# A change to a kernel

A Trainium2 kernel in Tile for eight cores. Each change is traced through the code before it is run; then its result is given, and at the end why.

## The inputs

From the reference program:

~~~python
kernel_name = 'mk_conv_seq_d2_conv_nchw256_cc1be4'
~~~

The reference program's inputs, by name, type and shape, before any split over the cores:

~~~text
x: bfloat16 [32, 256, 32, 32]
L0_conv_Wg: bfloat16 [128, 256]
L0_conv_bg: bfloat16 [128]
L0_conv_Wth: bfloat16 [128, 256]
L0_conv_bth: bfloat16 [128]
L0_conv_Wph: bfloat16 [128, 256]
L0_conv_bph: bfloat16 [128]
L0_conv_Ww: bfloat16 [256, 128]
L0_conv_bw: bfloat16 [256]
L0_conv_gamma: bfloat16 [256]
L0_conv_beta: bfloat16 [256]
L1_conv_weights: bfloat16 [256, 256, 3, 3]
L1_conv_gamma: bfloat16 [256]
L1_conv_beta: bfloat16 [256]
~~~

## The kernel

This version passes the check below. Parts that the changes do not touch are left out, as marked.

~~~python
import math
import ml_dtypes
import numpy as np
from concourse import bass, mybir
from concourse.libnrt import (
    PhysicalAddress,
    get_dma_mask_from_physical,
    logical_to_physical_core_id,
)
BF16 = mybir.dt.bfloat16
F16 = mybir.dt.float16
F32 = mybir.dt.float32
AF = mybir.ActivationFunctionType
ALU = mybir.AluOpType
ET = mybir.EngineType
AX = mybir.AxisListType
GROUPS = [list(range(8))]
J = 4
HW = 1024
PW = 34
EPS = 1e-5
G = 4
DIRECT = 2
NPIX = 32 * HW
O_X = 0
O_U = 16384
O_YP = 28672
O_ZZ = 36864
O_REC = 53248
O_P = 36864
O_TH = 69632
O_PH = 73728
O_G = 77824
O_YN = 84064
O_SGN = 90112
O_HS = 99328
O_UP = 108544
O_RAW = 117760
O_A = 127232
O_WY = 136576
O_V = 153664
O_YC = 153664
O_ZERO = 157760
def input_shard_spec():
    return {"x": (("core_a", "core_b", "hbm"), None, None, None)}
def kernel(tc, ins, outs):
# ... lines 47 to 51 left out
    with (
        tc.sbuf_pool(name="misc", bufs=1) as misc,
        tc.sbuf_pool(name="main", bufs=1) as main,
    ):
        xall = main.tile([128, J, 2, HW], BF16, name="x", offset=O_X)
        xt = [xall[:, j] for j in range(J)]
        wsm = misc.tile([128, 3, 256], BF16, name="wsm")
        ww = misc.tile([128, 2, 128], BF16, name="ww")
        identb = misc.tile([128, 128], BF16, name="identb")
        identh = misc.tile([128, 128], F16, name="identh")
        vecb = misc.tile([128, 16], BF16, name="vecb")
        vec = misc.tile([128, 16], F32, name="vec")
        raw = [main.tile([128, 2304], BF16, name=f"raw{h}", offset=O_RAW + h * 4608) for h in range(2)]
        def xview(j):
            return x_in[j].rearrange("(k p) h w -> p k (h w)", p=128)
        nc.scalar.dma_start(out=identb[:], in_=identb_d[:, :])
        for i, n in enumerate(("L0_conv_Wth", "L0_conv_Wph")):
            nc.scalar.dma_start(out=wsm[:, i, :], in_=ins[n][:, :])
        for k in range(2):
            nc.sync.dma_start(out=xt[0][:, k, :], in_=xview(0)[:, k, :])
        nc.sync.dma_start(out=wsm[:, 2, :], in_=ins["L0_conv_Wg"][:, :])
        with nc.allow_non_contiguous_dma("small vectors"):
            nc.gpsimd.dma_start(out=vecb[:, 0:1], in_=ins["L0_conv_bth"].rearrange("(p o) -> p o", o=1))
        nc.scalar.dma_start(out=ww[:], in_=ins["L0_conv_Ww"].rearrange("(k p) c -> p k c", p=128))
        nc.sync.dma_start(out=xt[1], in_=xview(1))
        wv = ins["L1_conv_weights"].rearrange("(k p) i a b -> k p (i a b)", p=128)
        for h in range(2):
            nc.sync.dma_start(out=raw[h][:], in_=wv[h])
        nc.sync.dma_start(out=xt[2], in_=xview(2))
        nc.sync.dma_start(out=xt[3], in_=xview(3))
        with nc.allow_non_contiguous_dma("small vectors"):
            for c, n in ((4, "L0_conv_gamma"), (6, "L0_conv_beta")):
                nc.sync.dma_start(out=vecb[:, c : c + 2], in_=ins[n].rearrange("(k p) -> p k", p=128))
            for c, n in ((8, "L1_conv_gamma"), (12, "L1_conv_beta")):
                for half in range(2):
                    nc.sync.dma_start(
                        out=vecb[half * 64 : half * 64 + 64, c : c + 4], in_=ins[n].rearrange("(g p) -> p g", p=64)
                    )
        nc.vector.tensor_copy(identh[:], identb[:])
        mhalf = misc.tile([128, 2], F32, name="mhalf")
        nc.gpsimd.memset(mhalf[:], -0.5)
        st1 = misc.tile([128, 2, 9, 6], F32, name="st1")
        mv1 = misc.tile([128, 2, 2], F32, name="mv1")
        rcv1 = misc.tile([128, 8, 4], F32, name="rcv1")
        gl1 = misc.tile([128, 2, 2], F32, name="gl1")
        s1 = misc.tile([128, 2], F32, name="s1")
        t1 = misc.tile([128, 2], F32, name="t1")
        tmp1 = misc.tile([128, 2], F32, name="tmp1")
        nm1 = misc.tile([128, 2], F32, name="nm1")
        asum = misc.tile([128, 2], F32, name="asum")
        asp = misc.tile([128, 2, 2], F32, name="asp")
        asg = misc.tile([128, 4], F32, name="asg")
        en = misc.tile([128, 4], F32, name="en")
        acc = misc.tile([128, G, 15], F32, name="acc")
        nc.gpsimd.memset(acc[:], 0.0)
        rsall = misc.tile([128, J, 8, 1], F32, name="rsall")
        inr = misc.tile([128, 2], F32, name="inr")
        inrb = misc.tile([128, 2], BF16, name="inrb")
        ones = misc.tile([128, 1], BF16, name="ones")
        flag = misc.tile([1, 1], mybir.dt.int32, name="flag")
        nc.gpsimd.memset(ones[:], 1.0)
        W1 = misc.tile([128, 2, 3, 64], BF16, name="W1")
        wT = misc.tile([128, 6, 128], BF16, name="wT")
        wwT = misc.tile([128, 2, 128], BF16, name="wwT")
        wyall = main.tile([128, J, 2, HW], F16, name="wy", offset=O_WY)
        wy = [wyall[:, j] for j in range(J)]
        U = main.tile([128, 2, 12, 256], BF16, name="U", offset=O_U)
        sgn = [main.tile([128, 9, 256], BF16, name=f"sgn{h}", offset=O_SGN + h * 4608) for h in range(2)]
        up = [main.tile([128, 2, 3, 256], BF16, name=f"up{h}", offset=O_UP + h * 3072) for h in range(2)]
        e02 = main.tile([128, 2, 3, 256], BF16, name="e02", offset=O_UP + 6144)
        def sign_weights(h, part):
            isl = slice(part * 128, part * 128 + 128)
            nc.scalar.activation(
                sgn[h][:, :, isl].rearrange("p t i -> p i t"),
                raw[h][:].rearrange("p (i t) -> p i t", t=9)[:, isl], AF.Sign,
            )
        def abs_weights(h, part):
            nc.vector.tensor_reduce(
                asp[:, h, part : part + 1], raw[h][:, part * 1152 : part * 1152 + 1152], AX.X, ALU.add,
                apply_absolute_value=True,
            )
            if part == 1:
                nc.vector.tensor_tensor(asum[:, h : h + 1], asp[:, h, 0:1], asp[:, h, 1:2], ALU.add)
        def prep_weights(h):
            nc.gpsimd.tensor_tensor(e02[:, h], sgn[h][:, 0:3], sgn[h][:, 6:9], ALU.add)
            nc.gpsimd.tensor_tensor(up[h][:, 0], e02[:, h], sgn[h][:, 3:6], ALU.add)
            nc.gpsimd.tensor_tensor(up[h][:, 1], e02[:, h], sgn[h][:, 3:6], ALU.subtract)
        def utrans(ps_tile, h, k, grp, eng):
            pt = ps_tile()
            for e in range(6):
                kk, kx = grp * 2 + e // 3, e % 3
                isl = slice(k * 128, (k + 1) * 128)
                if kk == 0:
                    src = sgn[h][:, kx, isl]
                elif kk == 3:
                    src = sgn[h][:, 6 + kx, isl]
                else:
                    src = up[h][:, kk - 1, kx, isl]
                nc.tensor.transpose(pt[:, e * 128 : (e + 1) * 128], src, identb[:])
            if eng is not None:
                evacuate_u(pt, h, k, grp, eng)
        def evacuate_u(pt, h, k, grp, eng):
            for half in range(2):
                e = grp * 6 + half * 3
                dst = U[:, k, e : e + 3, h * 128 : (h + 1) * 128]
                srcp = pt[:, half * 384 : half * 384 + 384].rearrange("p (e o) -> p e o", o=128)
                sc = 0.5 if half != grp else 1.0
                if eng == "v":
                    nc.vector.tensor_scalar_mul(dst, srcp, sc)
                else:
                    nc.scalar.activation(dst, srcp, AF.Copy, scale=sc)
        def w1trans(ps_tile):
            pt = ps_tile(BF16, 1024)
            for k in range(2):
                for kx in range(3):
                    e = k * 3 + kx
                    nc.tensor.transpose(
                        pt[:, e * 64 : e * 64 + 64], sgn[0][0:64, 3 + kx, k * 128 : (k + 1) * 128], identb[0:64, 0:64]
                    )
            nc.vector.tensor_copy(W1[:].rearrange("p a b c -> p (a b c)"), pt[:, :384])
        with tc.psum_pool(name="psA", bufs=1) as psA:
            def mm(dtype=F32, n=512):
                return psA.tile([128, n], dtype, name="mm", tag="mm", bufs=4)
            zero = main.tile([128, 512], BF16, name="zero", offset=O_ZERO)
            nc.vector.memset(zero[:], 0.0)
            def warm(n):
                ps = mm()
                for _ in range(n):
                    nc.tensor.matmul(ps[:], zero[:, :128], zero[:], start=True, stop=True)
            th, ph, gT, P, yn = {}, {}, {}, {}, {}
            def wtrans():
                pw = mm(BF16, 1024)
                for i in range(3):
                    for k in range(2):
                        q = i * 2 + k
                        nc.tensor.transpose(
                            pw[:, q * 128 : (q + 1) * 128], wsm[:, i, k * 128 : (k + 1) * 128], identb[:]
                        )
                nc.vector.tensor_copy(wT[:].rearrange("p a b -> p (a b)"), pw[:, :768])
            def wwtrans():
                pw = mm(BF16, 1024)
                for k in range(2):
                    nc.tensor.transpose(pw[:, k * 128 : (k + 1) * 128], ww[:, k, :], identb[:])
                nc.vector.tensor_copy(wwT[:].rearrange("p a b -> p (a b)"), pw[:, :256])
            pending = []
            def later(evacuate, wait=True):
                if wait:
                    pending.append(evacuate)
                else:
                    evacuate()
            def project(j, wi, n):
                d = ph if wi else th
                if n == 0:
                    o = (O_PH if wi else O_TH) + j % 2 * 2048
                    d[j] = main.tile([128, HW], F16, name=f"{'ph' if wi else 'th'}{j}", offset=o)
                ps = mm()
                for k in range(2):
                    nc.tensor.matmul(
                        ps[:], wT[:, wi * 2 + k, :], xt[j][:, k, n * 512 : (n + 1) * 512],
                        start=(k == 0), stop=(k == 1),
                    )
                dsl = d[j][:, n * 512 : (n + 1) * 512]
                if wi == 0 and j != 1 and j + n != 1:
                    later(lambda: nc.scalar.activation(dsl, ps[:], AF.Identity, bias=vec[:, 0:1]), j > 1)
                elif wi == 0:
                    nc.vector.tensor_scalar_add(dsl, ps[:], vec[:, 0:1])
                else:
                    nc.vector.tensor_copy(dsl, ps[:])
            def project_g(j, q):
                if q == 0:
                    gT[j] = main.tile([128, 8, 129], F16, name=f"g{j}", offset=O_G + j % 3 * 2080)
                    nc.gpsimd.memset(gT[j][:, :, 128:129], 1.0)
                ps = mm()
                for t in range(4):
                    m = q * 4 + t
                    for k in range(2):
                        nc.tensor.matmul(
                            ps[:, t * 128 : (t + 1) * 128], xt[j][:, k, m * 128 : (m + 1) * 128], wT[:, 4 + k, :],
                            start=(k == 0), stop=(k == 1),
                        )
# ... lines 232 to 234 left out
            def qkv(j):
                return [
                    lambda: project(j, 1, 0), lambda: project(j, 0, 0), lambda: project(j, 0, 1),
                    lambda: project(j, 1, 1), lambda: project_g(j, 0), lambda: project_g(j, 1),
                ]
            def ftile(j, m):
                if m == 0:
                    P[j] = main.tile([128, 8, HW], F16, name=f"P{j}", offset=O_P + (j % 2) * 16384)
                ps = psA.tile([128, HW], F32, name="f", tag="f", bufs=2)
                for n in range(2):
                    nc.tensor.matmul(
                        ps[:, n * 512 : (n + 1) * 512], ph[j][:, m * 128 : (m + 1) * 128],
                        th[j][:, n * 512 : (n + 1) * 512], start=True, stop=True,
                    )
                nc.scalar.activation(P[j][:, m, :], ps[:], AF.Exp)
            ypsum = {}
            def ytile(j, t):
                if t == 0:
                    yn[j] = main.tile([128, 8, 128], F16, name=f"yn{j}", offset=O_YN + (j % 2) * 2048)
# ... lines 254 to 274 left out
            def ytrans(j, n, tiles=range(4), eng="v"):
                a, b = tiles[0] * 128, tiles[-1] * 128 + 128
                pt = mm(F16, 1024)
                for t in tiles:
                    nc.tensor.transpose(pt[:, t * 128 : (t + 1) * 128], yn[j][:, n * 4 + t, :], identh[:])
                if tiles[0] == 0:
                    yc[j, n] = main.tile([128, 512], F16, name=f"yc{j}{n}", offset=O_YC + (j * 2 + n) % 4 * 1024)
                if eng == "v":
                    nc.vector.tensor_copy(yc[j, n][:, a:b], pt[:, a:b])
                else:
                    nc.scalar.copy(yc[j, n][:, a:b], pt[:, a:b])
            def wyout(j, n):
                for h in range(2):
                    ps = mm()
                    nc.tensor.matmul(ps[:], wwT[:, h, :], yc[j, n][:], start=True, stop=True)
                    nc.vector.bn_stats(st1[:, h, j * 2 + n, :], ps[:])
                    later(lambda h=h, ps=ps: nc.scalar.copy(wy[j][:, h, n * 512 : (n + 1) * 512], ps[:]))
            def fbank(dtype=F32, n=HW):
                return psA.tile([128, n], dtype, name="f", tag="f", bufs=2)
# ... lines 294 to 300 left out
                def stats(h):
                    nc.vector.bn_stats(st1[:, h, slot, :], part[h])
                    if w == 512:
                        nc.scalar.copy(wy[j][:, h, n * 512 : n * 512 + 512], part[h])
                    elif h == 1:
                        nc.scalar.copy(
                            wy[j][:, :, n * 512 + a : n * 512 + b], ps[0].rearrange("p (h c) -> p h c", h=2))
                return lambda: stats(0), lambda: stats(1)
            def in_range():
                r = rsall[:].rearrange("p a b c -> p (a b c)")
                junk = misc.tile([128, J * 8], BF16, name="junk")
                nc.vector.tensor_scalar(
                    junk[:], r, 1.0 / 60000.0, 0.0, ALU.is_ge, ALU.add, accum_out=inr[:, 0:1])
                nc.vector.tensor_scalar(
                    junk[:], r, 1.0 / 64.0, 0.0, ALU.is_le, ALU.add, accum_out=inr[:, 1:2])
            def count_flag(ps):
                for c in range(2):
                    nc.tensor.matmul(ps[0:1, 0:1], inrb[:, c : c + 1], ones[:], start=(c == 0), stop=(c == 1))
            def set_flag(ps):
                nc.vector.tensor_scalar(flag[:], ps[0:1, 0:1], float(2 * 128 * J * 8), None, ALU.not_equal)
            def shift1(k):
                nc.vector.scalar_tensor_tensor(
                    t1[:, k : k + 1], nm1[:, k : k + 1], s1[:, k : k + 1], vec[:, 6 + k : 7 + k], ALU.mult, ALU.add
                )
            def local_stats():
                for h in range(2):
                    nc.vector.bn_aggr(mv1[:, h, :], st1[:, h, :, :].rearrange("p a b -> p (a b)"))
                nc.vector.tensor_tensor(tmp1[:], mv1[:, :, 0], mv1[:, :, 0], ALU.mult)
                nc.vector.tensor_tensor(mv1[:, :, 1], tmp1[:], mv1[:, :, 1], ALU.add)
            def unsafe():
                return nc.values_load(flag[:], min_val=0, max_val=1) != 0
            def safe_attention(scratch, scores):
                o = 158784
                thf = main.tile([128, HW], F32, name="thf", offset=o)
                phf = main.tile([128, HW], F32, name="phf", offset=o + 4096)
                Ps = main.tile([128, HW], F16, name="Ps", offset=o + 8192)
                PT = main.tile([128, 8, 128], F16, name="PT", offset=o + 10240)
                gs = main.tile([128, 8, 128], F16, name="gs", offset=o + 12288)
                ys = main.tile([128, HW], F16, name="ys", offset=o + 14336)
                ycs = main.tile([128, 512], F16, name="ycs", offset=o + 16384)
                xs = main.tile([128, 2, HW], BF16, name="xs", offset=o + 17408)
                tht = main.tile([128, 128], F32, name="tht", offset=o + 21504)
                mx = misc.tile([128, 3], F32, name="mx")
# ... lines 344 to 349 left out
                with tc.For_i(0, J) as j:
# ... lines 351 to 389 left out
                    for n in range(2):
                        for t in range(4):
                            q = n * 4 + t
                            nc.tensor.transpose(
                                p0h[:, t * 128 : (t + 1) * 128], ys[:, q * 128 : (q + 1) * 128], identh[:]
                            )
                        nc.vector.tensor_copy(ycs[:], p0h[:, :512])
                        for h in range(2):
                            nc.tensor.matmul(p1, wwT[:, h, :], ycs[:], start=True, stop=True)
                            nc.vector.bn_stats(stf[:, h, bass.ds(j * 12 + n * 6, 6)], p1)
                            if n == 1:
# ... lines 401 to 403 left out
            with tc.manual_schedule(engines={ET.PE, ET.Activation, ET.DVE}):
# ... lines 405 to 412 left out
                for m in range(8):
                    ftile(0, m)
                    for piece in fill[: 2 if m < 2 else 1]:
                        piece()
                    fill = fill[2 if m < 2 else 1 :]
                abs_weights(0, 0)
                assert not fill
                for j in range(J - 1):
                    fill = {t: [] for t in range(8)}
# ... lines 422 to 461 left out
                ytile(j, 5)
                ytrans(j, 0, eng="s")
                ytile(j, 6)
                ytile(j, 7)
                ytrans(j, 1, (0, 1), eng="s")
                late = wyout_late(j, 0, 0, 512)
                in_range()
                u0 = mm(BF16, 1024)
                utrans(lambda: u0, 1, 0, 0, None)
                ytrans(j, 1, (2, 3), eng="s")
                evacuate_u(u0, 1, 0, 0, "s")
                for piece in late:
# ... lines 474 to 491 left out
                idle = mm()
                nc.tensor.matmul(idle[:], zero[:, :128], zero[:], start=True, stop=True)
                with tc.If(unsafe(), preferred_fallthrough_block=False):
                    safe_attention(scratch, scores)
# ... lines 496 to 498 left out
                for _ in range(11):
                    nc.tensor.matmul(idle[:], zero[:, :128], zero[:], start=True, stop=True)
            nc.vector.tensor_copy(vec[:, 4:16], vecb[:, 4:16])
            nc.vector.tensor_scalar_mul(vec[:, 4:6], vec[:, 4:6], math.sqrt(8.0))
            nc.vector.tensor_scalar_mul(vec[:, 8:12], vec[:, 8:12], math.sqrt(NPIX))
            with tc.collective(replica_groups=GROUPS, shared_outs=[rcv1[:]], sems=48) as cc:
                inc = cc.remote_dma_broadcast_einops(
                    rcv1[:], mv1[:].rearrange("p a b -> p (a b)"), remote_sem=cc.sems[0], repeat="R p f -> S p R f"
                )
                cc.wait_inc(cc.sems[0], inc, acquire=[rcv1[:]])
            with nc.allow_non_contiguous_dma("small vectors"):
                for half in range(2):
                    for q in range(2):
                        nc.sync.dma_start(
                            out=asg[half * 64 : half * 64 + 64, q::2], in_=asum[q * 64 : q * 64 + 64, :]
                        )
            nc.gpsimd.tensor_scalar_mul(asg[:], asg[:], 1.0 / (2304.0 * math.sqrt(EPS * NPIX)))
            nc.gpsimd.tensor_tensor(asg[:], asg[:], asg[:], ALU.mult)
            with tc.manual_schedule(engines={ET.DVE}):
                nc.vector.tensor_reduce(
                    gl1[:].rearrange("p a b -> p (a b)"), rcv1[:].rearrange("p r f -> p f r"), AX.X, ALU.add
                )
                nc.vector.scalar_tensor_tensor(
                    tmp1[:], gl1[:, :, 0], -0.125, gl1[:, :, 0], ALU.mult, ALU.mult
                )
                nc.vector.tensor_tensor(tmp1[:], tmp1[:], gl1[:, :, 1], ALU.add)
                nc.vector.tensor_scalar(tmp1[:], tmp1[:], 0.0, 8.0 * EPS, ALU.max, ALU.add)
                nc.gpsimd.tensor_tensor(tmp1[:], tmp1[:], mhalf[:], ALU.pow)
                nc.vector.tensor_scalar_mul(nm1[:], gl1[:, :, 0], -0.125)
                nc.vector.tensor_copy(wwT[0:1, 0, 0:1], identb[0:1, 0:1])
                nc.vector.tensor_tensor(s1[:], tmp1[:], vec[:, 4:6], ALU.mult)
                shift1(0)
        V = {}
        at = {}
        for j in range(J):
            for k in range(2):
                o = (O_A if j < 2 else O_RAW) + (j % 2 * 2 + k) * 2336
                at[j, k] = main.tile([128, PW * PW], BF16, name=f"a{j}{k}", offset=o)
                nc.gpsimd.memset(at[j, k][:], 0.0)
        rec = main.tile([128, 12, 7, 512], BF16, name="rec", offset=O_REC)
        zz = main.tile([128, G, J, 512], BF16, name="zz", offset=O_ZZ)
        with tc.psum_pool(name="psB", bufs=1) as psB:
            def bank():
                return psB.tile([128, 512], F32, name="M", tag="M", bufs=8)
            def aview(j, k):
                return at[j, k][:].rearrange("p (h w) -> p h w", w=PW)
            vt = {}
            def normalise(j, k):
                slot = (j * 2 + k) % 3
                if slot == 2:
                    vt[j, k] = misc.tile([128, HW], F16, name="vt", tag="vt", bufs=1)
                else:
                    o = O_YP + 4096 + slot * 2048
                    vt[j, k] = main.tile([128, HW], F16, name=f"vt{j}{k}", offset=o)
                if (j, k) == (0, 0):
                    nc.vector.tensor_scalar(
                        vt[j, k][:, :512], wy[j][:, k, :512], s1[:, 0:1], t1[:, 0:1], ALU.mult, ALU.add)
                    nc.scalar.activation(
                        vt[j, k][:, 512:], wy[j][:, k, 512:], AF.Identity, bias=t1[:, 0:1], scale=s1[:, 0:1])
                else:
                    nc.vector.tensor_scalar(
                        vt[j, k][:], wy[j][:, k, :], s1[:, k : k + 1], t1[:, k : k + 1], ALU.mult, ALU.add)
            def residual(j, k):
                av = aview(j, k)
                pieces = 2 if (j, k) == (0, 0) else 1
                rows = 32 // pieces
                for p in range(pieces):
                    csl = slice(p * rows * 32, (p + 1) * rows * 32)
                    z = xt[j][:, k, csl]
                    nc.vector.tensor_tensor(z, vt[j, k][:, csl], z, ALU.add)
                    nc.scalar.activation(
                        av[:, 1 + p * rows : 1 + (p + 1) * rows, 1:33], z.rearrange("p (h w) -> p h w", w=32), AF.Sign)
                for half in range(2):
                    for q in range(2):
                        nc.sync.dma_start(
                            out=zz[half * 64 : half * 64 + 64, k * 2 + q, j, :],
                            in_=xt[j][q * 64 : q * 64 + 64, k, half * 512 : half * 512 + 512],
                        )
            def wino_in(j, k, parts=range(4)):
                if k == 0 and 1 in parts:
                    V[j] = main.tile([128, 2, 4, 16, PW], BF16, name=f"V{j}", offset=O_V + j * 8704)
                a = aview(j, k)
                d = [a[:, i : i + 31 : 2, :] for i in range(4)]
                ops = (
                    (1, nc.vector, d[1], d[2], ALU.add), (2, nc.vector, d[2], d[1], ALU.subtract),
                    (0, nc.vector, d[0], d[2], ALU.subtract), (3, nc.gpsimd, d[1], d[3], ALU.subtract),
                )
                for c, eng, p, q, op in ops:
                    if c in parts:
                        eng.tensor_tensor(V[j][:, k, c], p, q, op)
            def ypt(g, j):
                return main.tile([128, 512], F16, name=f"yp{g}{j}", offset=O_YP + (g % 2) * 4096 + j * 1024)
            yp = {}
            def conv_direct(g, j):
                assert g == 0
                ps = bank()
                i = 0
                for k in range(2):
                    a = aview(j, k)
                    for ky in range(3):
                        for kx in range(3):
                            w = W1[:, k, kx, :] if ky == 1 else U[:, k, (9 if ky else 0) + kx, 0:64]
                            for half in range(2):
                                nc.tensor.matmul(
                                    ps[half * 64 : half * 64 + 64, :], w,
                                    a[:, half * 16 + ky : half * 16 + ky + 16, kx : kx + 32],
                                    start=(i == 0), stop=(i == 17), tile_position=(0, 64 * half),
                                )
                            i += 1
                y = yp[g, j] = ypt(g, j)
                nc.scalar.activation(y[:], ps[:], AF.Copy, accum_out=acc[:, g, 2 * j : 2 * j + 1])
                sq = misc.tile([128, 512], F16, name="sq", tag="sq", bufs=1)
                nc.scalar.activation(sq[:], ps[:], AF.Square, accum_out=acc[:, g, 8 + j : 9 + j])
            M, c1 = {}, {}
            def conv_pe(g, j):
                for pair in ((1, 2), (0, 3)):
                    ps = bank()
                    for o, kk in enumerate(pair):
                        M[g, j, kk] = ps[:, o * 256 : o * 256 + 256]
                        i = 0
                        for k in range(2):
                            for kx in range(3):
                                for half in range(2):
                                    nc.tensor.matmul(
                                        ps[half * 64 : half * 64 + 64, o * 256 : o * 256 + 256],
                                        U[:, k, kk * 3 + kx, g * 64 : g * 64 + 64],
                                        V[j][:, k, kk, half * 8 : half * 8 + 8, kx : kx + 32],
                                        start=(i == 0), stop=(i == 5), tile_position=(0, 64 * half),
                                    )
                                i += 1
                    if pair == (1, 2):
                        c1[g, j] = misc.tile([128, 512], F16, name="c1", tag="c1", bufs=3)
                        nc.scalar.copy(c1[g, j][:], ps[:])
            def conv_out(g, j):
                c = c1[g, j]
                ca = misc.tile([128, 512], F16, name="ca", tag="ca", bufs=1)
                y = yp[g, j] = ypt(g, j)
                yv = y[:].rearrange("p (t r w) -> p t r w", r=2, w=32)
                def r8(ap):
                    return ap.rearrange("p (t w) -> p t w", w=32)
                nc.vector.tensor_tensor(ca[:, :256], c[:, :256], c[:, 256:], ALU.add)
                nc.vector.tensor_tensor(ca[:, 256:], c[:, :256], c[:, 256:], ALU.subtract)
                nc.vector.scalar_tensor_tensor(
                    yv[:, :, 0, :], r8(ca[:, :256]), 0.0, r8(M[g, j, 0]), ALU.add, ALU.add,
                    accum_out=acc[:, g, 2 * j : 2 * j + 1],
                )
                nc.vector.scalar_tensor_tensor(
                    yv[:, :, 1, :], r8(ca[:, 256:]), 0.0, r8(M[g, j, 3]), ALU.add, ALU.subtract,
                    accum_out=acc[:, g, 2 * j + 1 : 2 * j + 2],
                )
                if j == J - 1:
                    sqv = misc.tile([128, 8, 32], F16, name="sqv", tag="sqv", bufs=1)
                    nc.vector.scalar_tensor_tensor(
                        sqv[:], yv[:, :, 1, :], 1.0, yv[:, :, 1, :], ALU.mult, ALU.mult, accum_out=acc[:, g, 14:15])
                    sq = misc.tile([128, 256], F16, name="sq", tag="sqh", bufs=1)
                    nc.scalar.activation(
                        sq[:].rearrange("p (t w) -> p t w", w=32), yv[:, :, 0, :], AF.Square,
                        accum_out=acc[:, g, 8 + j : 9 + j])
                else:
                    sq = misc.tile([128, 512], F16, name="sq", tag="sq", bufs=1)
                    nc.scalar.activation(sq[:], y[:], AF.Square, accum_out=acc[:, g, 8 + j : 9 + j])
            phase = tc.manual_schedule(engines={ET.PE, ET.Activation, ET.DVE, ET.Pool})
            phase.__enter__()
            halves = [(j, k) for j in range(J) for k in range(2)]
            normalise(0, 0)
            shift1(1)
            residual(0, 0)
            normalise(0, 1)
            for i in range(1, 6):
                normalise(*halves[i + 1])
                residual(*halves[i])
            conv_direct(0, 0)
            nc.vector.reciprocal(en[:], asg[:])
            normalise(3, 1)
            residual(3, 0)
            residual(3, 1)
            for d in range(2):
                nc.gpsimd.tensor_scalar_mul(acc[:, :, 12 + d], en[:], 1.0 / 32)
            conv_direct(0, 1)
            for j in (2, 3, 0):
                wino_in(j, 0)
                wino_in(j, 1)
            conv_pe(0, 2)
            conv_pe(0, 3)
            conv_out(0, 2)
            wino_in(1, 0, (1, 2, 3))
            conv_out(0, 3)
            wino_in(1, 0, (0,))
            wino_in(1, 1)
            for g in range(G):
                rcv2 = misc.tile([128, 2, 8, 15], F32, name=f"rcv2{g}")
                gl2 = misc.tile([128, 2], F32, name=f"gl2{g}")
                tm2 = misc.tile([128, 2], F32, name=f"tm2{g}")
                s2 = misc.tile([128, 1], F32, name=f"s2{g}")
                t2 = misc.tile([128, 1], F32, name=f"t2{g}")
                slots = [(g * 4 + j) % 12 for j in range(J)]
                with tc.collective(
                    replica_groups=GROUPS, shared_outs=[rcv2[:]], sems=1, stream="stats"
                ) as cc:
                    inc = 0
                    for dst in range(2):
                        for src in range(2):
                            inc += cc.remote_dma_broadcast_einops(
                                rcv2[dst * 64 : dst * 64 + 64, src], acc[src * 64 : src * 64 + 64, g, :],
                                remote_sem=cc.sems[0], repeat="R p f -> S p R f",
                            )
                    cc.wait_inc(cc.sems[0], inc, acquire=[rcv2[:]])
                with tc.collective(
                    replica_groups=GROUPS, shared_outs=[rec[:, s] for s in slots], sems=2 * J + 2, stream=f"ship{g % 2}",
                    alternate_barrier_sems=True,
                ) as cc:
                    if g + 1 < G:
                        conv_pe(g + 1, 0)
                    nc.vector.tensor_reduce(
                        gl2[:, 0:1], rcv2[:, :, :, 0:8].rearrange("p a r f -> p (a r) f"), AX.XY, ALU.add
                    )
                    nc.vector.tensor_reduce(
                        gl2[:, 1:2], rcv2[:, :, :, 8:15].rearrange("p a r f -> p (a r) f"), AX.XY, ALU.add
                    )
                    nc.vector.scalar_tensor_tensor(
                        tm2[:, 1:2], gl2[:, 0:1], -1.0 / NPIX, gl2[:, 0:1], ALU.mult, ALU.mult
                    )
                    nc.vector.tensor_scalar(
                        tm2[:, 1:2], tm2[:, 1:2], gl2[:, 1:2], en[:, g : g + 1], ALU.add, ALU.max)
                    nc.gpsimd.tensor_tensor(tm2[:, 1:2], tm2[:, 1:2], mhalf[:, 0:1], ALU.pow)
                    nc.vector.tensor_scalar_mul(tm2[:, 0:1], gl2[:, 0:1], -1.0 / NPIX)
                    nc.vector.tensor_tensor(s2[:], tm2[:, 1:2], vec[:, 8 + g : 9 + g], ALU.mult)
                    nc.vector.scalar_tensor_tensor(
                        t2[:], tm2[:, 0:1], s2[:], vec[:, 12 + g : 13 + g], ALU.mult, ALU.add
                    )
                    for j in range(J):
                        vb = misc.tile([128, 512], BF16, name="vb", tag="vb", bufs=3)
                        if j % 2 == 0:
                            nc.vector.tensor_scalar(vb[:], yp[g, j][:], s2[:], t2[:], ALU.mult, ALU.add)
                        else:
                            nc.scalar.activation(vb[:], yp[g, j][:], AF.Identity, bias=t2[:], scale=s2[:])
                        o = zz[:, g, j, :]
                        nc.vector.tensor_tensor(o, vb[:], o, ALU.add)
                    ship(tc, cc, out, zz, rec, slots, g)
                if g + 1 < G:
                    for j in range(J):
                        if j + 1 < J:
                            conv_pe(g + 1, j + 1)
                        conv_out(g + 1, j)
            phase.__exit__(None, None, None)
def ship(tc, cc, out, zz, rec, slots, g):
    nc = tc.nc
    csl = slice(g * 64, (g + 1) * 64)
    for arm in tc.SwitchCoreId([ET.Pool, ET.SP], n=128):
        r = arm.logical % 8
        base = arm.logical - r
        phys = [logical_to_physical_core_id(base + q, arm.node_id_4) for q in range(8)]
        masks = [None] + [get_dma_mask_from_physical(phys[q], phys[0]) for q in range(1, 8)]
        bits = [0] + [m.bit_count() for m in masks[1:]]
        near = [q for q in range(1, 8) if bits[q] == 16]
        far = [q for q in range(1, 8) if bits[q] != 16]
        if r == 0:
            cc.wait_entry_barrier(synchronizes=[])
            ov = out.rearrange("(r j) c a b -> j c r (a b)", j=J)
            for j in range(J):
                eng = nc.sync if j < 2 else nc.gpsimd
                eng.dma_start(
                    out=ov[j, csl, 0].rearrange("c (h n) -> h c n", h=2),
                    in_=zz[:, g, j],
                )
            for j in range(J):
                for q, ranks in enumerate((near, far)):
                    assert ranks == list(range(ranks[0], ranks[-1] + 1))
                    rsl = slice(ranks[0] - 1, ranks[-1])
                    dst = rec[:, slots[j], rsl]
                    cc.wait_inc(cc.sems[2 * j + q], sum(bits[a] for a in ranks), acquire=[dst])
                    for half in range(2):
                        nc.sync.dma_start(
                            out=ov[j, csl, ranks[0] : ranks[-1] + 1, half * 512 : half * 512 + 512],
                            in_=rec[half * 64 : half * 64 + 64, slots[j], rsl],
                        )
        else:
            pa = PhysicalAddress.from_phys(phys[0], node_id=arm.node_id_4)
            for j in range(J):
                cc.remote_dma(
                    rec[:, slots[j], r - 1, :], zz[:, g, j, :],
                    remote_sem=cc.sems[2 * j + (r in far)], pid=pa.pnc, routing_id=pa.rid,
                    dma_engine_mask=masks[r], local_sem=cc.sems[2 * J + (r in far)],
                )
            cc.wait_inc(
                cc.sems[2 * J + (r in far)], J * bits[r], acquire_for_writing=[zz[:, g]],
                block_collective=(g == G - 1),
            )
~~~

## The check

Each version is built for the chip and then run in the instruction-level simulator with its race detector on. The run must end, and the outputs must be finite and agree with the reference within bounds. A version can fail by a data race, a semaphore race, a deadlock, NaN or inf, wrong values, a read of memory that it has not written, or a refusal by the build. The simulator fills memory that was never written with NaN and refuses most reads of bytes that still belong to an earlier tile. Tile gives a tile its slot at its first write; tiles of one tag take their slots in the order in which the code first writes them, while other ready work may be reordered; a deadlock over slots is found when the kernel is built.

## Change 1, to the kernel above

~~~diff
--- before.py
+++ after.py
@@ -20,7 +20,6 @@
 PW = 34
 EPS = 1e-5
 G = 4
-DIRECT = 2
 NPIX = 32 * HW
 O_X = 0
 O_U = 16384
@@ -110,6 +109,7 @@
         ones = misc.tile([128, 1], BF16, name="ones")
         flag = misc.tile([1, 1], mybir.dt.int32, name="flag")
         nc.gpsimd.memset(ones[:], 1.0)
+        diag = misc.tile([128, 2, 128], F16, name="diag")
         W1 = misc.tile([128, 2, 3, 64], BF16, name="W1")
         wT = misc.tile([128, 6, 128], BF16, name="wT")
         wwT = misc.tile([128, 2, 128], BF16, name="wwT")
@@ -527,7 +527,6 @@
                 nc.vector.tensor_scalar_mul(nm1[:], gl1[:, :, 0], -0.125)
                 nc.vector.tensor_copy(wwT[0:1, 0, 0:1], identb[0:1, 0:1])
                 nc.vector.tensor_tensor(s1[:], tmp1[:], vec[:, 4:6], ALU.mult)
-                shift1(0)
         V = {}
         at = {}
         for j in range(J):
@@ -550,42 +549,43 @@
                 else:
                     o = O_YP + 4096 + slot * 2048
                     vt[j, k] = main.tile([128, HW], F16, name=f"vt{j}{k}", offset=o)
-                if (j, k) == (0, 0):
-                    nc.vector.tensor_scalar(
-                        vt[j, k][:, :512], wy[j][:, k, :512], s1[:, 0:1], t1[:, 0:1], ALU.mult, ALU.add)
+                nc.vector.tensor_scalar(
+                    vt[j, k][:], wy[j][:, k, :], s1[:, k : k + 1], t1[:, k : k + 1], ALU.mult, ALU.add)
+            def residual(j, k):
+                z = xt[j][:, k, :]
+                nc.vector.tensor_tensor(z, vt[j, k][:], z, ALU.add)
+                if j > 0:
                     nc.scalar.activation(
-                        vt[j, k][:, 512:], wy[j][:, k, 512:], AF.Identity, bias=t1[:, 0:1], scale=s1[:, 0:1])
-                else:
-                    nc.vector.tensor_scalar(
-                        vt[j, k][:], wy[j][:, k, :], s1[:, k : k + 1], t1[:, k : k + 1], ALU.mult, ALU.add)
-            def residual(j, k):
-                av = aview(j, k)
-                pieces = 2 if (j, k) == (0, 0) else 1
-                rows = 32 // pieces
-                for p in range(pieces):
-                    csl = slice(p * rows * 32, (p + 1) * rows * 32)
-                    z = xt[j][:, k, csl]
-                    nc.vector.tensor_tensor(z, vt[j, k][:, csl], z, ALU.add)
-                    nc.scalar.activation(
-                        av[:, 1 + p * rows : 1 + (p + 1) * rows, 1:33], z.rearrange("p (h w) -> p h w", w=32), AF.Sign)
+                        aview(j, k)[:, 1:33, 1:33], z.rearrange("p (h w) -> p h w", w=32), AF.Sign)
                 for half in range(2):
                     for q in range(2):
                         nc.sync.dma_start(
                             out=zz[half * 64 : half * 64 + 64, k * 2 + q, j, :],
                             in_=xt[j][q * 64 : q * 64 + 64, k, half * 512 : half * 512 + 512],
                         )
-            def wino_in(j, k, parts=range(4)):
-                if k == 0 and 1 in parts:
+            def sign_first():
+                zp = {}
+                for k in range(2):
+                    for n in range(2):
+                        zp[k, n] = bank()
+                        nc.tensor.matmul(
+                            zp[k, n][:], identb[:], xt[0][:, k, n * 512 : (n + 1) * 512], start=True, stop=False)
+                for k in range(2):
+                    nc.vector.tensor_scalar_mul(diag[:, k, :], identh[:], s1[:, k : k + 1])
+                    shift1(k)
+                    for n in range(2):
+                        nc.tensor.matmul(
+                            zp[k, n][:], diag[:, k, :], wy[0][:, k, n * 512 : (n + 1) * 512], start=False, stop=True)
+                        nc.scalar.activation(
+                            aview(0, k)[:, 1 + n * 16 : 17 + n * 16, 1:33],
+                            zp[k, n][:].rearrange("p (h w) -> p h w", w=32), AF.Sign, bias=t1[:, k : k + 1])
+            def wino_in(j, k, c, eng):
+                if j not in V:
                     V[j] = main.tile([128, 2, 4, 16, PW], BF16, name=f"V{j}", offset=O_V + j * 8704)
                 a = aview(j, k)
                 d = [a[:, i : i + 31 : 2, :] for i in range(4)]
-                ops = (
-                    (1, nc.vector, d[1], d[2], ALU.add), (2, nc.vector, d[2], d[1], ALU.subtract),
-                    (0, nc.vector, d[0], d[2], ALU.subtract), (3, nc.gpsimd, d[1], d[3], ALU.subtract),
-                )
-                for c, eng, p, q, op in ops:
-                    if c in parts:
-                        eng.tensor_tensor(V[j][:, k, c], p, q, op)
+                p, q, op = ((0, 2, ALU.subtract), (1, 2, ALU.add), (2, 1, ALU.subtract), (1, 3, ALU.subtract))[c]
+                eng.tensor_tensor(V[j][:, k, c], d[p], d[q], op)
             def ypt(g, j):
                 return main.tile([128, 512], F16, name=f"yp{g}{j}", offset=O_YP + (g % 2) * 4096 + j * 1024)
             yp = {}
@@ -646,7 +646,7 @@
                     yv[:, :, 1, :], r8(ca[:, 256:]), 0.0, r8(M[g, j, 3]), ALU.add, ALU.subtract,
                     accum_out=acc[:, g, 2 * j + 1 : 2 * j + 2],
                 )
-                if j == J - 1:
+                if j == (0 if g else J - 1):
                     sqv = misc.tile([128, 8, 32], F16, name="sqv", tag="sqv", bufs=1)
                     nc.vector.scalar_tensor_tensor(
                         sqv[:], yv[:, :, 1, :], 1.0, yv[:, :, 1, :], ALU.mult, ALU.mult, accum_out=acc[:, g, 14:15])
@@ -659,32 +659,42 @@
                     nc.scalar.activation(sq[:], y[:], AF.Square, accum_out=acc[:, g, 8 + j : 9 + j])
             phase = tc.manual_schedule(engines={ET.PE, ET.Activation, ET.DVE, ET.Pool})
             phase.__enter__()
-            halves = [(j, k) for j in range(J) for k in range(2)]
-            normalise(0, 0)
-            shift1(1)
-            residual(0, 0)
-            normalise(0, 1)
-            for i in range(1, 6):
+            def wino_all(j):
+                for k in range(2):
+                    wino_in(j, k, 3, nc.gpsimd)
+                for c in (1, 2, 0):
+                    for k in range(2):
+                        wino_in(j, k, c, nc.vector)
+            sign_first()
+            halves = [(j, k) for j in range(1, J) for k in range(2)]
+            normalise(*halves[0])
+            for i in range(4):
                 normalise(*halves[i + 1])
                 residual(*halves[i])
-            conv_direct(0, 0)
             nc.vector.reciprocal(en[:], asg[:])
-            normalise(3, 1)
-            residual(3, 0)
-            residual(3, 1)
             for d in range(2):
                 nc.gpsimd.tensor_scalar_mul(acc[:, :, 12 + d], en[:], 1.0 / 32)
-            conv_direct(0, 1)
-            for j in (2, 3, 0):
-                wino_in(j, 0)
-                wino_in(j, 1)
+            residual(3, 0)
+            conv_direct(0, 0)
+            wino_all(1)
+            normalise(3, 1)
+            residual(3, 1)
+            conv_pe(0, 1)
+            wino_all(2)
             conv_pe(0, 2)
+            wino_all(3)
+            for c in (3, 0):
+                for k in range(2):
+                    wino_in(0, k, c, nc.gpsimd)
+            conv_out(0, 1)
             conv_pe(0, 3)
             conv_out(0, 2)
-            wino_in(1, 0, (1, 2, 3))
+            normalise(0, 0)
+            normalise(0, 1)
             conv_out(0, 3)
-            wino_in(1, 0, (0,))
-            wino_in(1, 1)
+            residual(0, 0)
+            residual(0, 1)
+            order = [1, 2, 3, 0]
             for g in range(G):
                 rcv2 = misc.tile([128, 2, 8, 15], F32, name=f"rcv2{g}")
                 gl2 = misc.tile([128, 2], F32, name=f"gl2{g}")
@@ -708,7 +718,7 @@
                     alternate_barrier_sems=True,
                 ) as cc:
                     if g + 1 < G:
-                        conv_pe(g + 1, 0)
+                        conv_pe(g + 1, order[0])
                     nc.vector.tensor_reduce(
                         gl2[:, 0:1], rcv2[:, :, :, 0:8].rearrange("p a r f -> p (a r) f"), AX.XY, ALU.add
                     )
@@ -735,11 +745,15 @@
                         o = zz[:, g, j, :]
                         nc.vector.tensor_tensor(o, vb[:], o, ALU.add)
                     ship(tc, cc, out, zz, rec, slots, g)
+                if g == 0:
+                    for c in (1, 2):
+                        for k in range(2):
+                            wino_in(0, k, c, nc.vector)
                 if g + 1 < G:
-                    for j in range(J):
-                        if j + 1 < J:
-                            conv_pe(g + 1, j + 1)
-                        conv_out(g + 1, j)
+                    for i in range(J):
+                        if i + 1 < J:
+                            conv_pe(g + 1, order[i + 1])
+                        conv_out(g + 1, order[i])
             phase.__exit__(None, None, None)
 def ship(tc, cc, out, zz, rec, slots, g):
     nc = tc.nc
~~~

### Trace

1. The diff, in order.
 - `DIRECT` goes; no printed line uses it.
 - `diag`, [128, 2, 128] F16, is added to `misc`: 512 bytes per partition.
 - `shift1(0)` leaves the statistics block.
 - `normalise` loses the (0,0) split; `residual` is one piece and signs only for `j > 0`.
 - `sign_first` is new: four `M` banks, `identb`, `diag`, `xt[0]`, `wy[0]`, `t1`, `at[0,k]`.
 - `wino_in` takes one component and an engine.
 - `conv_out` moves the `sqv` path to j=0 for g>0.
 - The phase is reordered: image 1 becomes Winograd, image 0 comes last.
 - `wino_in(0, k, 1/2)` runs after the g=0 shipment; `conv_pe` and `conv_out` follow `order = [1, 2, 3, 0]`.

2. Is `t1` written before every read? `sign_first` runs `shift1(0)` and `shift1(1)` on VectorE, each before the Sign that takes `bias=t1[:, k : k + 1]`. `normalise(1,0)` follows both. `s1` is complete from the earlier block, and `diag[:, k, :]` is written before the matmul that reads it. All are tile accesses, so Tile places the waits.

3. Are the new matmuls legal? The first pair is BF16 `identb` with BF16 `xt[0]`; the second is F16 `diag` with F16 `wy[0]`. Each output is 512 fp32, exactly one bank. Four groups are open at once, and the Trainium skill says a `first_mm` clears the bits of its whole bank on the written quadrants. The four are in four separate `M` banks, so no group clears another. `start=False, stop=True` adds s1·wy to x, and the Sign adds t1: the normalised residual's sign. ScalarE may read PSUM and write BF16 SBUF.

4. Does this change the values? Formerly F16 `vt` was added and rounded to BF16 before the sign; now the sum is fp32 with s1 rounded to F16. The relative error of s1 is about 2^-11, like the old F16 rounding of `vt`. Only signs within rounding of zero can differ. `residual(0, k)` still forms the shortcut as before, after the identity matmuls have read `xt[0]`; this write-after-read is tracked.

5. PSUM tag `M`, 8 slots. `sign_first` takes 1–4, `conv_direct(0,0)` 5, `conv_pe(0,1)` 6 and 7, `conv_pe(0,2)` 8 and then slot 1 again, whose Sign is early on ScalarE. `conv_pe(0,3)` takes slots 2 and 3. `conv_pe(1,1)` takes 4 and 5; both readers precede. `conv_pe(1,2)` takes 6 and 7, read by the c1 copy of (0,1) and by `conv_out(0,1)`, both earlier. No wait points forward.

6. Tag `c1`, 3 slots: (0,1), (0,2), then (0,3) after `conv_out(0,1)`. The fourth, (1,1), needs `conv_out(0,1)`, which is earlier on VectorE. In the loop at most two are live. It holds.

7. Buffers `vt`. Slot (2j+k)%3 gives (1,0)→2, (1,1)→0, (2,0)→1, (2,1)→2, (3,0)→0, (3,1)→1, (0,0)→0, (0,1)→1. `normalise(2,1)` at i=2 reuses the `vt` tag after `residual(1,0)` at i=0. `normalise(3,0)` at i=3 reuses slot 0 after `residual(1,1)`. `normalise(3,1)` follows `residual(2,0)`. `normalise(0,0)` and `(0,1)` follow `residual(3,0)` and `(3,1)`. These bytes, 32768 to 36864, become `yp` of g=1 only after `residual(0,1)`.

8. `V` and its readers. `wino_all(1)` precedes `conv_pe(0,1)`; likewise 2 and 3. `V[0]` gets components 3 and 0 from GpSimd before the loop, and 1 and 2 from VectorE inside g=0. Its first reader is `conv_pe(1, 0)`, last in `order`, after that block. GpSimd operands are SBUF only. `conv_direct(0,0)` uses `at[0]`; image 1's direct convolution is replaced by Winograd, with `conv_out(0,1)` filling acc columns 2 and 3.

9. Column 14 of `acc`: g=0 writes it at j=3, g≥1 at j=0. One write per g, with the half-square in `8 + j`. No double count; column 0 or 1 of g=0's direct image keeps its zero memset where unused.

10. Space. Main ends at O_V + 4·8704 = 188480. The printed `misc` tiles, padded to 32 bytes: constants, weights and small vectors 7008, with `diag` 7520; `vt` 2048; `sq`, `sqv`, `sqh` 2048; `c1` 3072, `ca` 1024, `vb` 3072; the four g sets 3840 + 512. Total 23136. The sum is 211616 against about 208 KiB usable (224 KiB less the 16 KiB the Trainium skill sets aside for descriptors). About 1,200 bytes remain; left-out lines may hold a few small tiles, so the total is not fully formed, but the printed part fits.

11. Does `rec` collide with late reads? `rec` spans 53248 to 139264. `at[0,k]` lies at 127232 to 131904, inside slot 10 (124928–132096) and no other. Previously every read of `at` preceded the loop. Now `wino_in(0, k, 1/2)` reads `at[0]` after the g=0 collective names `rec[:, s] for s in slots` with slots 0–3, bytes 53248 to 81920. Physically g=0 and g=1 (to 110592) touch nothing of `at[0]`. g=2 uses slots 8–11, and its collective opens after those reads in program order. `wy[0]` meets slot 11 only, and its last read is `normalise(0,1)`, before the loop.

12. Could slot assignment still stall? If `rec` as a whole takes its slot at its g=0 use, that use must wait for the VectorE `wino_in(0, ...)`. Those instructions read `at[0]` and write `V[0]`; neither needs `rec`. The VectorE work ahead of them needs `rcv2`, `zz` and the GpSimd `ALU.pow` of g=0. A cycle arises only if the collective's opening sits on GpSimd ahead of that `pow` in the fixed order and waits for `rec`. The printed code puts the barrier wait and sends in `ship`, after the `pow`; where the ready signal is issued is not printed. This stays open, as a build-time deadlock, without a printed line that makes it certain.

13. Semaphores. Counts, `sems=2 * J + 2`, streams and waits in `ship` are unchanged. The rank-0 and sender arms wait on the same numbers. The extra VectorE work sits outside the collectives, so no new increment exists.

14. Weighing. Data flow, banks, tags and sums close. The riskiest new access is the read of `at[0,k]` after `rec` has come into use; `slots = [(g * 4 + j) % 12 for j in range(J)]` keeps g=0 and g=1 off those bytes. The residual risk is a slot cycle over `rec` (D), then space (H). The forecast is a pass, with moderate confidence.

Verdict before the run: it passes the check (chance of passing: 62 in 100).

### Result

The version deadlocked.

~~~text
concourse.bass_interp.DeadlockException: Deadlock detected!
Tile rec_1228 (needed by I-1590, InstRemoteDMABroadcastHostgenTriggerAnt from kernel.py::716) is waiting for a slot of tag 'offset=53248 bytes=86016 bufs=1 align_bytes=32' of pool 'main' (bufs=1); live tiles on the bytes of that tag's free slots: a00_1212, a01_1214.
If tiles on the same bytes must be live at the same time, give one of them other bytes, for example with offset= or a larger ring window.
Core 0, ins I-1591, InstRegisterAlu from kernel.py::716 deadlocked waiting for instruction I-1590, InstRemoteDMABroadcastHostgenTriggerAnt from kernel.py::716 to start in instruction I-1591
Core 0, ins I-1648, InstTensorTensor from kernel.py::733 deadlocked waiting for instruction I-1591, InstRegisterAlu from kernel.py::716 to start in instruction I-1648
Core 0, ins I-1650, InstTensorTensor from kernel.py::735 deadlocked waiting for instruction I-1648, InstTensorTensor from kernel.py::733 to complete in instruction I-1650
Core 0, ins I-1651, InstTensorScalarPtr from kernel.py::736 deadlocked waiting for instruction I-1650, InstTensorTensor from kernel.py::735 to complete in instruction I-1651
Core 0, ins I-1653, InstTensorScalarPtr from kernel.py::742 deadlocked waiting for instruction I-1651, InstTensorScalarPtr from kernel.py::736 to complete in instruction I-1653
Core 0, ins I-1653, InstTensorScalarPtr from kernel.py::742 deadlocked waiting for instruction I-1650, InstTensorTensor from kernel.py::735 to complete in instruction I-1653
Core 0, ins I-1654, InstTensorTensor from kernel.py::746 deadlocked waiting for instruction I-1653, InstTensorScalarPtr from kernel.py::742 to complete in instruction I-1654
Core 0, ins I-1656, InstActivation from kernel.py::744 deadlocked waiting for instruction I-1651, InstTensorScalarPtr from kernel.py::736 to complete in instruction I-1656
[cut]
~~~

## Trying a fix

Step 12 named this cycle: opening I-1590 (716) needs `rec_1228`, held off by `a00_1212` and `a01_1214`; `pow` I-1648 (733) queues behind I-1591. The rest is cut. Splitting `rec` by four slots keeps the late `wino_in(0, ...)` reads and frees g=0 from those bytes.

~~~diff
--- before.py
+++ after.py
@@ -535,5 +535,5 @@
                 at[j, k] = main.tile([128, PW * PW], BF16, name=f"a{j}{k}", offset=o)
                 nc.gpsimd.memset(at[j, k][:], 0.0)
-        rec = main.tile([128, 12, 7, 512], BF16, name="rec", offset=O_REC)
+        rec = [main.tile([128, J, 7, 512], BF16, name=f"rec{i}", offset=O_REC + i * J * 7168) for i in range(3)]
         zz = main.tile([128, G, J, 512], BF16, name="zz", offset=O_ZZ)
         with tc.psum_pool(name="psB", bufs=1) as psB:
@@ -702,5 +702,5 @@
                 s2 = misc.tile([128, 1], F32, name=f"s2{g}")
                 t2 = misc.tile([128, 1], F32, name=f"t2{g}")
-                slots = [(g * 4 + j) % 12 for j in range(J)]
+                slots = list(range(J))
                 with tc.collective(
                     replica_groups=GROUPS, shared_outs=[rcv2[:]], sems=1, stream="stats"
@@ -715,5 +715,5 @@
                     cc.wait_inc(cc.sems[0], inc, acquire=[rcv2[:]])
                 with tc.collective(
-                    replica_groups=GROUPS, shared_outs=[rec[:, s] for s in slots], sems=2 * J + 2, stream=f"ship{g % 2}",
+                    replica_groups=GROUPS, shared_outs=[rec[g % 3][:, s] for s in slots], sems=2 * J + 2, stream=f"ship{g % 2}",
                     alternate_barrier_sems=True,
                 ) as cc:
@@ -745,5 +745,5 @@
                         o = zz[:, g, j, :]
                         nc.vector.tensor_tensor(o, vb[:], o, ALU.add)
-                    ship(tc, cc, out, zz, rec, slots, g)
+                    ship(tc, cc, out, zz, rec[g % 3], slots, g)
                 if g == 0:
                     for c in (1, 2):
~~~

The three tiles start at 53248, 81920 and 110592, so the total stays 86016 bytes. All of `at` lies in the third, first needed by g=2, after the late reads. g=3 reuses the first tile, as before. The address of every shipment is unchanged. What remains is a fault hidden behind the deadlock, such as sign flips from F16 `diag` or space in left-out lines; a pass is likely. Chance of passing: 85 in 100.

The patched version passed the check.

The run confirms that the g=0 opening no longer waits for `a00` and `a01`, and that no second fault shows in the simulator; the patched version was not run on a chip. The patch cures the fault and gives up no part of the change: the `wino_in(0, ...)` reads of components 1 and 2 stay after the g=0 shipment. By the same rule, calling them before the loop should also mend it, but would take that delay back; that was not run.

## Why change 1 failed

A placed tile takes its byte range as a whole at its first use, even where that use names only `rec[:, s] for s in slots`. The message shows it: the opening asks for the whole of `rec`, 86016 bytes, not for four slots. It waits for `a00` and `a01`, whose last reads, the late `wino_in(0, ...)` calls, stand on VectorE behind work that needs the `pow`; the `pow` stands on Pool behind the opening. The printed messages reach the VectorE work of the g=0 block; that the late reads stand behind it follows from the manual order in the code. Before the change every `wino_in` stood before the loop, so all reads of `at` were over when the first collective named `rec`.

On a chip. The build stops while the instructions are being ordered, so no program exists and nothing reaches a chip.

The trace in hindsight. Step 12 had the right question and left it open: "where the ready signal is issued is not printed". Step 11 had rested on slot indices, "Physically g=0 and g=1 (to 110592) touch nothing of `at[0]`", though allocation goes by tile, not by slice. Its forecast then went by the barrier wait and the sends in `ship`, after the `pow`, as if nothing asked for `rec` earlier. The printed `with tc.collective(`, with `shared_outs=[rec[:, s] for s in slots]`, opens before the `pow`, and Pool is in the phase's `manual_schedule`, so whatever Pool issues at the opening stands ahead of it. Step 14 then ranked the slot cycle below a pass on the slice argument. The patched version makes that argument hold for allocation too: with one tile for each four slots, g=0 and g=1 take no bytes of `at`, and g=2 asks for them after the last reads.

Step 11's remark that `wy[0]` meets slot 11 only does hold: it starts at 136576, and slot 11 is 132096 to 139264. With `rec` as one tile, though, `wy` had to be dead before the first use of `rec`. Its last read, in `normalise(0, 1)`, is before the loop.

To carry over. When a change moves a tile's last read past the first use of a large tile laid over the same bytes, compare the whole byte ranges of the two tiles, not the slices touched, and follow the manual order from that first use, a collective's opening included, to the read that would release the bytes.
